# A change to a kernel

A Trainium2 kernel in raw Bass. Each change is traced through the code before it is run; then its result is given, and at the end why.

## The inputs

The reference program's inputs, by name, type and shape:

~~~text
L0_attn_x: float16 [4, 512, 512]
L0_attn_Wq: float16 [512, 512]
L0_attn_Wk: float16 [512, 128]
L0_attn_Wv: float16 [512, 128]
L0_attn_Wo: float16 [512, 512]
L0_ffn_SU_ug: float32 [512]
L0_ffn_SU_dp: float32 [2048]
L0_ffn_Wscale_ug: float32 [4096]
L0_ffn_Wscale_dp: float32 [512]
L0_ffn_W_up: float32 [2048, 512]
L0_ffn_W_gate: float32 [2048, 512]
L0_ffn_W_down: float32 [512, 2048]
L1_attn_Wq: float32 [384, 512]
L1_attn_Wk: float32 [384, 512]
L1_attn_Wv: float32 [384, 512]
L1_attn_Wo: float32 [512, 384]
L1_attn_Wb: float32 [6, 512]
L1_attn_Wa: float32 [6, 512]
L1_attn_Wg: float32 [384, 512]
L1_attn_conv_q: float32 [384, 4]
L1_attn_conv_k: float32 [384, 4]
L1_attn_conv_v: float32 [384, 4]
L1_attn_o_norm_w: float32 [64]
L1_attn_A_log: float32 [6]
L1_attn_dt_bias: float32 [6]
L1_ffn_up_weight: float32 [2048, 512]
L1_ffn_down_weight: float32 [512, 2048]
L1_ffn_up_scale: float32 [2048]
L1_ffn_down_scale: float32 [512]
L1_ffn_output_scale: float32 [1]
~~~

## The kernel

This version passes the check below. Parts that the changes do not touch are left out, as marked.

~~~python
import concourse.bass as bass
from concourse import mybir
from contextlib import ExitStack
F32 = mybir.dt.float32
F16 = mybir.dt.float16
I32 = mybir.dt.int32
ALU = mybir.AluOpType
ACT = mybir.ActivationFunctionType
AX = mybir.AxisListType
P = 128
B, T, D = 4, 512, 512
KT = D // P
TT = T // P
NT = B * TT
NH, NKV = 32, 8
G = NH // NKV
DH = D // NH
# ... lines 18 to 88 left out
def layer0(nc, d, x1_dram):
    ctx = ExitStack()
    with ctx:
        def sb(name, shape, dt):
            return ctx.enter_context(nc.sbuf_tensor(name, shape, dt))
        def sem(name):
            return ctx.enter_context(nc.semaphore(name))
        bank = [ctx.enter_context(nc.psum_tensor(f"bank{i}", [P, 512], F32)) for i in range(8)]
        SA, SB, OB, GB, MISC = bank[0:2], bank[2:4], bank[4], bank[5:7], bank[7]
        ident = sb("ident", [P, P], F16)
# ... lines 99 to 106 left out
        wo = sb("wo", [P, KT, D], F16)
# ... lines 108 to 125 left out
        st = sb("st", [P, NT, 6], F32)
        mv = sb("mv", [P, NT, 2], F32)
        sd = sb("sd", [P, NT], F32)
        rs = sb("rs", [P, NT], F32)
# ... lines 130 to 146 left out
        fd = sb("fd", [P, 2, D], F32)
        th = sb("th", [P, 2, D], F32)
# ... lines 149 to 156 left out
        S = {n: sem(n) for n in (
            "x_in0", "x_in1", "x_in2", "x_in3", "const_in", "w_in0", "w_in1", "dn_in0", "dn_in1", "proj_in", "wo_in", "had_in", "scal_in",
            "stats", "mvr", "sd_ready", "rs_ready", "xn_ready",
            "amax_ready", "amax_all", "pow_a", "pow_b", "suc_ready", "bf1", "ug_hi_ready", "sc_ready", "dbf", "dn_ready",
            "init", "slots_set", "heads_in0", "heads_in1", "heads_in2", "heads_in3",
            "sa_ps", "max_done", "sb_ps", "p_ready", "pv_done", "o_free", "rl_ready", "o_done", "oT_ready",
# ... lines 163 to 380 left out
            def scale_down(n):
                k = GO["down", n]
                v.wait_ge(S["gb_full"], k + 1)
                v.wait_ge(S["gb_took"], k)
                if n >= 2:
                    v.wait_ge(S["x1_ready"], n - 1)
                v.tensor_tensor(fd[:, n % 2, :], GB[k % 2][:, :], wsd[:, :], ALU.mult).then_inc(S["gb_took"], 1)
            def second_gate(n):
                v.wait_ge(S["th_ready"], n + 1)
                v.scalar_tensor_tensor(th[:, n % 2, :], th[:, n % 2, :], 1.0, fd[:, n % 2, :],
                                       ALU.add, ALU.mult).then_inc(S["g2_done"], 1)
            def gated(n):
                v.wait_ge(S["g2_done"], n + 1)
                v.wait_ge(S["mb_full"], MB["wo", n] + 1)
                v.scalar_tensor_tensor(fd[:, n % 2, :], MISC[:, :], 0.5, th[:, n % 2, :],
                                       ALU.mult, ALU.mult).then_inc(S["mb_took"], 1)
            def residual(n):
                v.wait_ge(S["mb_took"], MB["wo", n] + 1)
                v.wait_ge(S[f"xres_in{n % 2}"], 16 * (n // 2 + 1))
                v.tensor_tensor(x1[:, n % 2, :], fd[:, n % 2, :], xres[:, n % 2, :], ALU.add).then_inc(S["x1_ready"], 1)
# ... lines 401 to 438 left out
        def _(a):
# ... lines 440 to 454 left out
            def high_half(n):
# ... lines 456 to 459 left out
                a.activation(ug_hi[:, kt, c * 512:(c + 1) * 512], GB[k % 2][:, :], ACT.Copy,
                             scale=suc[:, p % 2, kt:kt + 1]).then_inc(S["ug_hi_ready"], 1)
            def evict_dn(n):
# ... lines 463 to 466 left out
                a.activation(dn[:, DN_HOME[ft], :], GB[k % 2][:, :], ACT.Copy,
                             scale=sudn[:, ft:ft + 1]).then_inc(S["gb_took"], 1)
# ... lines 469 to 486 left out
            def exps(n):
# ... lines 488 to 490 left out
                a.activation(probs[:, n % (2 * G), :], SB[n % 2][:, :], ACT.Exp,
                             scale=float(DH) ** -0.5).then_inc(S["p_ready"], 1)
# ... lines 493 to 540 left out
        def _(pe):
            pe.wait_ge(S["const_in"], 32)
            def turn_x(n):
                (b, kt), k = divmod(n, KT), GO["xnT", n]
                pe.wait_ge(S["xn_ready"], (b + 1) * TT)
                if k >= 2:
                    pe.wait_ge(S["gb_took"], k - 1)
                bk = GB[k % 2][:, :].bitcast(F16)
                for tt in range(TT):
                    mm = pe.transpose(bk[:, tt * P:(tt + 1) * P], xn(b)[:, tt, kt * P:(kt + 1) * P], ident[:, :])
                mm.then_inc(S["gb_full"], 1)
# ... lines 552 to 709 left out
HD = 64
LH = 6
KW = LH * HD
MT = KW // P
NM = 3 * MT
HH = 3
NW1 = 4 * KW + 2 * LH
CONV = 4
BS = 16
NB = P // BS
# ... lines 720 to 737 stand in the diff
            a += [(b, "sT")] if tt == 1 else []
            v += [(b, "KK", tt, 0), (b, "KK", tt, 1), (b, "KQ", tt, 0), (b, "KQ", tt, 1)]
        for tt in range(TT + 1):
            inv, rec = tt < TT, tt > 0
            v += inv * [(b, "X", tt, 4)]
# ... lines 743 to 759 stand in the diff
    ctx = ExitStack()
    with ctx:
        def sb(name, shape, dt=F32):
            return ctx.enter_context(nc.sbuf_tensor(name, shape, dt))
        def sem(name):
            return ctx.enter_context(nc.semaphore(name))
        vbank = [ctx.enter_context(nc.psum_tensor(f"vbank{i}", [P, 512], F32)) for i in range(3)]
        abank = [ctx.enter_context(nc.psum_tensor(f"abank{i}", [P, 512], F32)) for i in range(3)]
        fbank = [ctx.enter_context(nc.psum_tensor(f"fbank{i}", [P, 512], F32)) for i in range(2)]
        ident16 = sb("l1_ident16", [P, P], F16)
        cmat = sb("cmat", [P, 4, P])
        ident, upto, after, ones = (cmat[:, i, :] for i in range(4))
# ... lines 772 to 779 left out
        down = sb("down", [P, HT, D], F16)
        wo1 = sb("wo1", [P, MT, D])
        cw = sb("cw", [P, NM, CONV])
        usn = sb("usn", [P, HT])
        dsc = sb("dsc", [P, D])
# ... lines 785 to 794 left out
        hid = sb("hid", [P, 2, HT, T], F16)
        xT = sb("xT", [P, KT, 2, T], F16)
        st = sb("l1_st", [P, TT, 6])
        mv = sb("l1_mv", [P, TT, 2])
        rs0 = sb("rs0", [P, TT])
        rs = sb("l1_rs", [P, TT])
        pre = sb("pre", [P, 2, CONV - 1 + T])
        ca = sb("ca", [P, T])
        ct = sb("ct", [P, T])
        r32 = sb("r32", [P, T])
        sil = sb("sil", [P, NM, T])
        yT = sb("yT", [P, MT, T])
# ... lines 807 to 810 left out
        vec = sb("vec", [P, TT, 3 * LH])
# ... lines 812 to 824 left out
        tok = sb("tok", [P, 8, KW])
        Rv, Kt, V2, U, t1, gt = (tok[:, i, :] for i in (0, 1, 2, 3, 5, 6))
        outs = tok[:, 4, :], tok[:, 7, :]
        S_ = sb("S_", [P, 2, MT, HD])
# ... lines 829 to 835 stand in the diff
        silf = sil[:, :, :].rearrange("p a b -> p (a b)").bitcast(F16)
        xh = silf[:, 0:TT * D].rearrange("p (t n) -> p t n", t=TT)
        xl = silf[:, TT * D:2 * TT * D].rearrange("p (t n) -> p t n", t=TT)
        bigf = big[:, :, :, :].rearrange("p a b c -> p (a b c)")
        xb = bigf[:, 0:TT * D].rearrange("p (t n) -> p t n", t=TT)
        xs = bigf[:, TT * D:2 * TT * D].rearrange("p (t n) -> p t n", t=TT)
        wst = bigf[:, 2 * TT * D:2 * TT * D + KT * NW1].rearrange("p (k n) -> p k n", k=KT)
        tokf = tok[:, :, :].rearrange("p a b -> p (a b)")
        l_in, l_s, t_t, prod, t_n = (tokf[0:2 * SYS, i * 2 * BS * BS:(i + 1) * 2 * BS * BS].rearrange(
# ... lines 845 to 850 stand in the diff
            "pe": ["v_full", "a_full", "f_full", "down_full", "sq_used"],
            "act": ["a_took", "RT_r", "tanh_c", "tb_r", "ez_r", "lz_r", "tap", "gate_t", "osq", "th_r", "r32_r"],
            "dve": ["v_took", "st_r", "mv_r", "rs0_r", "xs_r", "xh_r", "xl_r", "conv", "sil_r", "beta_r", "az_r",
                    "spl_r", "g_r", "small_r", "gcs_r", "kS_r", "V2_r", "ssS_r", "oss_r", "or_r", "y_r", "fd_r", "g2_r",
# ... lines 855 to 859 left out
        S = {n: sem("l1_" + n) for n in sum(OWN.values(), []) + [
            "const", "w_in0", "w_in1", "wo_in", "up_in0", "up_in1", "dn_in0", "dn_in1",
            "turns", "m_h", "m_r", "m_a", "m_p", "un_r", "w1h_r", "w1l_r", "up_r", "down_r",
            "pads", "usn_r", "dsc_r", "negA_r", "onw_r"]}
        def past(eng, name, n):
            if n > 0:
                eng.wait_ge(S[name], n)
# ... lines 867 to 872 left out
        block = ctx.enter_context(nc.Block())
# ... lines 874 to 880 stand in the diff
            for t, n in ((ident16, "ident16"), (cmat, "cmat"), (rowm, "rowm"), (blocks, "blocks"), (hsel, "hsel"),
                         (cw, "cw"), (usn, "up_scale")):
# ... lines 883 to 892 left out
            for b in range(B):
# ... lines 894 to 899 left out
                def load_blocks(pair):
                    sp.wait_ge(S["lt_out"], (b * TT + 2 * pair + 2) * 16)
                    for par in range(2):
                        tt = 2 * pair + par
# ... lines 904 to 909 stand in the diff
                sp.wait_ge(S["a_took"], AI[b, "sT"] + 1)
# ... lines 911 to 927 left out
                load_blocks(1)
# ... lines 929 to 942 stand in the diff
        def _(pool):
            pool.memset(pre[:, :, 0:CONV - 1], 0.0).then_inc(S["pads"], 1)
            pool.memset(expo[:, :], -0.5).then_inc(S["pads"], 1)
            pool.memset(onec[:, :], 1.0).then_inc(S["pads"], 1)
            def rsqrt_var(n):
                pool.wait_ge(S["rs0_r"], n + 1)
                pool.tensor_tensor(rs[:, :], rs0[:, :], expo[:, 0:TT], ALU.pow).then_inc(S["rs_r"], 1)
# ... lines 950 to 958 left out
            pool.wait_ge(S["zeros"], 1)
# ... lines 960 to 968 stand in the diff
                    if tt:
                        pool.wait_ge(S["a_full"], AI[b, "DT", tt - 1, 1] + 1)
# ... lines 971 to 983 left out
                for tt in range(TT):
# ... lines 985 to 990 left out
                    if tt == TT - 3:
                        pool.memset(t_t.rearrange("p s a c -> p (s a c)"), 0.0).then_inc(S["eye_r"], 1)
# ... lines 993 to 1005 stand in the diff
                    if tt >= 2:
                        pool.wait_ge(S["v_took"], VI[b, "Z", tt - 2] + 1)
                    for i, dst in enumerate((Tm, TTm)):
                        pool.tensor_tensor(dst[tt % 2].rearrange("p h (c j) -> p h c j", c=HD // BS),
                                           Tc[i][:, tt, :, :].rearrange("p h (c j) -> p h c j", c=1).to_broadcast([P, LH, HD // BS, BS]),
                                           blocks[:, :].rearrange("p (h c j) -> p h c j", h=1, c=HD // BS).to_broadcast([P, LH, HD // BS, BS]),
                                           ALU.mult).then_inc(S["T0_r"], 1)
                onto_diagonal(0)
                for tt in range(TT + 1):
# ... lines 1015 to 1052 stand in the diff
                                apply_absolute_value=True).then_inc(S["m_h"], 1)
            v.wait_ge(S["m_h"], 2)
# ... lines 1055 to 1083 left out
            for b in range(B):
                def take(*key):
                    v.wait_ge(S["v_full"], VI[(b, *key)] + 1)
                    return vbank[VI[(b, *key)] % 3]
                def mats(bk):
                    return bk[:, 0:HH * P].rearrange("p (h c) -> p h c", h=HH)
                def conv(m):
# ... lines 1091 to 1094 left out
                    for i in range(1, CONV):
                        if i > 1:
                            v.wait_ge(S["conv"], n * (CONV - 1) + i - 1)
                        v.scalar_tensor_tensor(c[:, :], src[:, i:i + T], cw[:, cm, i:i + 1], c[:, :], ALU.mult,
                                               ALU.add).then_inc(S["conv"], 1)
                def silu(m):
                    n = b * NM + m
                    v.wait_ge(S["tanh_c"], n + 1)
# ... lines 1103 to 1109 stand in the diff
                                ab[:, :].rearrange("p (t c) -> p t c", t=1).to_broadcast([P, TT, 2 * LH]),
# ... lines 1111 to 1117 stand in the diff
                v.wait_ge(S["tb_r"], b + 1)
                v.tensor_scalar(beta, tb, 0.5, 0.5, ALU.mult, ALU.add).then_inc(S["beta_r"], 1)
# ... lines 1120 to 1129 left out
                v.tensor_scalar(ssq[:, :, 0:LH], bk[:, :, 0:LH], 4e-6, float(HD), ALU.add, ALU.mult).then_inc(S["v_took"], 1)
# ... lines 1131 to 1175 left out
                for p in range(2):
                    v.tensor_copy(gcs[64 * p:64 * p + 64, :, :], vec[64 * p:64 * p + 64, :, 2 * LH + p:3 * LH:2]).then_inc(S["gcs_r"], 1)
                v.memset(S_[:, 0, :, :], 0.0).then_inc(S["S0_r"], 1)
                invert_blocks(1)
# ... lines 1180 to 1185 stand in the diff
                    v.tensor_tensor(heads(o), heads(o), hb(os_[:, 2, :], HD), ALU.mult).then_inc(S["or_r"], 1)
                    v.wait_ge(S["or_r"], n + 1)
                    v.wait_ge(S["gw_r"], n + 1)
                    v.tensor_tensor(o, o, gt, ALU.mult).then_inc(S["y_r"], 1)
                for tt in range(TT + 1):
# ... lines 1191 to 1206 left out
                        v.tensor_tensor(T_[HD:P], bk[HD:P], hb(sn[:, tt, :], HD)[HD:P], ALU.mult).then_inc(S["v_took"], 1)
# ... lines 1208 to 1217 left out
                    if rec:
# ... lines 1219 to 1222 left out
                        for hf in range(2):
                            bk = take("S", rt, hf)[:, 0:KW].rearrange("p (i h c) -> p i h c", i=2, h=HH)
                            v.tensor_tensor(every(t1, hf), bk[:, 0], hb(nbg[:, rt, hf:LH:2], HD), ALU.mult).then_inc(S["kS_r"], 1)
# ... lines 1226 to 1231 stand in the diff
                        fill4()
                    if rec:
                        cur, nxt = rt % 2, (rt + 1) % 2
                        v.wait_ge(S["gcs_r"], (b + 1) * 2)
                        v.tensor_tensor(ssS[:, :, :], S_[:, cur, :, :], gcs[:, rt, :].rearrange("p (h c) -> p h c", c=1).to_broadcast([P, MT, HD]),
# ... lines 1237 to 1248 stand in the diff
                                        ALU.add).then_inc(S["v_took"], 1)
                        v.wait_ge(S["osq"], w + 1)
                        v.tensor_reduce(os_[:, 0, :], heads(t1), AX.X, ALU.add).then_inc(S["oss_r"], 1)
                        v.wait_ge(S["oss_r"], w * 2 + 1)
# ... lines 1253 to 1273 stand in the diff
                for kt in kts:
                    a.wait_ge(S["a_full"], AI[n, "xT", kt] + 1)
                    a.activation(xT[:, kt, :, :].rearrange("p a b -> p (a b)"), abank[AI[n, "xT", kt] % 3][:, :].bitcast(F16), ACT.Copy).then_inc(S["a_took"], 1)
# ... lines 1277 to 1285 left out
            for i in range(2):
                a.wait_ge(S[f"dn_in{i}"], 16)
                a.activation(down[:, i * HT // 2:(i + 1) * HT // 2], dnst[i], ACT.Sign).then_inc(S["down_r"], 1)
# ... lines 1289 to 1294 stand in the diff
                    return abank[AI[(b, *key)] % 3]
# ... lines 1296 to 1305 stand in the diff
                    past(a, "conv", (n - 1) * (CONV - 1) if m >= 2 else b * NM * (CONV - 1))
                    a.activation(pre[:, m % 2, CONV - 1:], take("pre", m)[:, :], ACT.Copy, scale=un[:, :]).then_inc(S["a_took"], 1)
                    a.wait_ge(S["a_took"], AI[b, "pre", m] + 1)
# ... lines 1309 to 1311 left out
                    a.activation(cas[m % 3][:, :], pre[:, m % 2, 0:T], ACT.Copy, scale=cw[:, ORDER[m], 0:1]).then_inc(S["tap"], 1)
                def tanh_conv(m):
                    n = b * NM + m
# ... lines 1315 to 1322 stand in the diff
                def decays(tt):
# ... lines 1324 to 1341 left out
                tanh_conv(7)
# ... lines 1343 to 1378 stand in the diff
                        bk = heads(take("Y", tt, 5)[:, 0:KW])
                        a.activation(T_[h2:HD, :, 0:h2], bk[h2:HD, :, 0:h2], ACT.Copy).then_inc(S["a_took"], 1)
# ... lines 1381 to 1385 left out
                        bk = heads(take("YT", tt, 5)[:, 0:KW])
                        a.activation(RT[0:h2, :, h2:HD], bk[0:h2, :, h2:HD], ACT.Copy).then_inc(S["RT_r"], 1)
                        a.activation(RT[HD:HD + h2, :, HD + h2:P], bk[HD:HD + h2, :, h2:HD], ACT.Copy).then_inc(S["a_took"], 1)
# ... lines 1389 to 1402 stand in the diff
            def turn_x(n, kts):
                for kt in kts:
# ... lines 1405 to 1411 stand in the diff
            turn_x(0, range(KT))
            for b in range(B):
                def vfill(*key):
                    n = VI[(b, *key)]
                    past(pe, "v_took", n - 2)
                    return vbank[n % 3]
                def afill(*key):
                    n = AI[(b, *key)]
                    past(pe, "a_took", n - 2)
                    return abank[n % 3]
# ... lines 1422 to 1430 left out
                def x_half(i, kt):
                    return xT[:, kt, i, :]
# ... lines 1433 to 1439 stand in the diff
                        for i in range(2):
# ... lines 1441 to 1446 stand in the diff
                def pre_tile(m):
                    bk = afill("pre", m)
                    three(bk[:, :], lambda i, kt: w1[:, i, kt, ORDER[m] * P:(ORDER[m] + 1) * P], x_half).then_inc(S["a_full"], 1)
                pre_tile(0)
                bk = vfill("bat")
                pe.wait_ge(S["a_took"], AI[b, "ba"] + 1)
                for tt in range(TT):
# ... lines 1454 to 1459 stand in the diff
                    for tt in range(TT):
                        c = tt * 2 * LH + 2 * ORDER[m]
                        mm = pe.matmul(bk[:, c:c + 2], sqf[:, tt * P:(tt + 1) * P], hsel[:, :], start=True, stop=True)
                    mm.then_inc(S["sq_used"], 1)
# ... lines 1464 to 1469 stand in the diff
                        squares(m - 3)
# ... lines 1471 to 1497 left out
                for tt in range(TT):
# ... lines 1499 to 1507 left out
                        pe.sem_inc(S["v_full"], 1)
# ... lines 1509 to 1512 left out
                    if tt == 1:
# ... lines 1514 to 1538 stand in the diff
                            pe.wait_ge(S["T0_r"], (b * TT + tt) * 2 + 1)
                        else:
                            pe.wait_ge(S["v_took"], VI[b, "Y", tt, lv - 1] + 1)
# ... lines 1542 to 1570 left out
                    if rec:
# ... lines 1572 to 1581 left out
                        for i, base in enumerate((MT, 0)):
                            for j in range(HH):
                                for hf in range(2):
                                    mm = pe.matmul(banks[hf][:, cols(i * HH + j)], head(base, hf + 2 * j, rt),
# ... lines 1586 to 1623 stand in the diff
                            q = 64 * (hh % 2)
                            mm = pe.matmul(bk[q:q + 64, (hh // 2) * HD:(hh // 2 + 1) * HD], Kt[:, hh * HD:(hh + 1) * HD],
                                           U[:, hh * HD:(hh + 1) * HD], start=True, stop=True)
                        mm.then_inc(S["v_full"], 1)
                    if inv:
                        bk = vfill("Z", tt)
                        pe.wait_ge(S["a_took"], AI[b, "YT", tt, 5] + 1)
                        pe.wait_ge(S["v_took"], VI[b, "X", tt, 6] + 1)
# ... lines 1632 to 1659 stand in the diff
    def rows(a):
# ... lines 1661 to 1669 left out
    wo = a["L0_attn_Wo"].reshape(KT, 2, G, DH, D).transpose(0, 2, 1, 3, 4)
# ... lines 1671 to 1724 left out
~~~

## The check

Each version is built for the chip and then run in the instruction-level simulator with its race detector on. The run must end, and the outputs must be finite and agree with the reference within bounds. A version can fail by a data race, a semaphore race, a deadlock, NaN or inf, wrong values, a read of memory that it has not written, or a refusal by the build. The simulator fills memory that was never written with NaN and refuses most reads of bytes that still belong to an earlier tile. The race detector takes semaphore waits and drains, with what follows from them, as order. Queue order serves between TensorE's matmuls and transposes, except in the row-tile case below; on another engine it does not order a compute instruction's write after an earlier compute instruction's read, whatever the distance. It also counts as data races, when nothing orders them, two engines on one PSUM bank and 32-partition quadrant, reads included; two matmuls from different row tiles of one tiling mode into one bank and quadrant; and two Pool instructions in which different Q7 cores both read or both write the same 16 partitions, the cores being counted from each operand's start partition. A wait on an engine's compute instruction covers its earlier compute instructions. Most reads of SBUF or PSUM bytes last written under another tensor's name are refused, padding included.

## Change 1, to the kernel above

~~~diff
--- before.py
+++ after.py
@@ -720,18 +720,15 @@
 LEVELS = (4, 5, 6)
 SYS = LH * NB
 ORDER = (3, 4, 5, 0, 1, 2, 6, 7, 8)
-UP_HEAD = 2
-UP_EARLY = 4
-UP_MID = 10
-TURNS = ((), (0,), (1,), (2, 3))
-UP_STEP = (1, 1, 1, 1, 0)
+UP_AT = ((), range(2, 4), range(4, 12), range(12, 16))
 HT = 2048 // P
 XRAISE, WRAISE = 64.0, 128.0
 def bank_order():
     v, a = [], [(0, "xT", k) for k in range(KT)]
     for b in range(B):
-        v += [(b, "bat"), (b, "ss")]
-        a += [(b, "ba")] + [(b, "pre", m) for m in range(NM - 1)] + [(b, "vec")]
+        v += [(b, "bat")] + [(b - 1, "wo", TT - 1)] * (b > 0) + [(b, "ss")]
+        a += [(b, "ba"), (b, "pre", 0)] + [(b - 1, "yT", TT - 1)] * (b > 0)
+        a += [(b, "pre", m) for m in range(1, NM - 1)] + [(b, "vec")]
         for tt in range(TT):
             a += [(b, "DT", tt, 0), (b, "DT", tt, 1)]
             a += [(b, "pre", NM - 1)] if tt == 0 else []
@@ -743,17 +740,21 @@
             v += rec * [(b, "k", tt - 1), (b, "v", tt - 1), (b, "S", tt - 1, 0), (b, "S", tt - 1, 1)]
             v += inv * [(b, "Y", tt, 4), (b, "YT", tt, 4)]
             v += rec * [(b, "gate", tt - 1)]
+            v += (tt > 2) * [(b, "wo", tt - 3)]
+            turn = tt == TT and b + 1 < B
             a += (tt > 1) * [(b, "yT", tt - 2)]
+            a += turn * [(b + 1, "xT", 0), (b + 1, "xT", 1)]
             v += inv * [(b, "X", tt, 5)]
             a += rec * [(b, "U", tt - 1)]
             a += inv * [(b, "Y", tt, 5), (b, "YT", tt, 5)]
             v += rec * [(b, "O", tt - 1)]
+            a += turn * [(b + 1, "xT", 2), (b + 1, "xT", 3)]
             v += inv * [(b, "X", tt, 6)]
             v += rec * [(b, "SU", tt - 1)]
             v += inv * [(b, "Z", tt)]
-        v += [(b, "wo", tt) for tt in range(TT)]
-        a += [(b, "yT", TT - 1)]
-        a += [(b + 1, "xT", k) for k in range(KT)] if b + 1 < B else []
+        v += [(b, "wo", TT - 2)]
+    v += [(B - 1, "wo", TT - 1)]
+    a += [(B - 1, "yT", TT - 1)]
     return {k: n for n, k in enumerate(v)}, {k: n for n, k in enumerate(a)}
 def layer1(nc, d, x1_dram, lt_dram, s_dram, t_dram, out_dram):
     VI, AI = bank_order()
@@ -829,7 +830,7 @@
         ssS = sb("ssS", [P, MT, HD])
         os_ = sb("os_", [P, 3, LH])
         res = sb("res", [P, 2, D])
-        fd, th, sqf, ba = ca, ct, yT[:, 0, :], yT[0:2 * LH, 1, :]
+        th = ct
         cas, r32s = (ca, r32, res[:, 0, :]), (r32, ct)
         Tc = [t[:, :].rearrange("p (t h c) -> p t h c", t=TT, h=LH) for t in
               (ca[:, 0:TT * LH * BS], pre[:, 0, CONV - 1:CONV - 1 + TT * LH * BS])]
@@ -845,6 +846,16 @@
             "p (s a c) -> p s a c", s=2, a=BS) for i in range(5))
         hidf = hid[:, :, :, :].rearrange("p a b c -> p (a b c)").bitcast(F32)
         upst = hidf.rearrange("p (k n) -> p k n", k=KT)
+        ROW = T // 2
+        hrows = hidf.rearrange("p (r n) -> p r n", n=ROW)
+        def gate2(tt):
+            return hrows[:, 0:8, tt * HD:(tt + 1) * HD]
+        def split(t):
+            return t.rearrange("p (r n) -> p r n", n=HD)
+        sqf = hidf[:, 30 * ROW:32 * ROW]
+        ba = hidf[0:2 * LH, 28 * ROW:30 * ROW]
+        xb1 = hidf[:, 16 * ROW:24 * ROW].rearrange("p (t n) -> p t n", t=TT)
+        XB, XS, XH, XL = (xb,) + (xb1,) * (B - 1), (xs,) + (xb1,) * (B - 1), (xh,) + (hid[:, 0, 8:12, :],) * (B - 1), (xl,) + (hid[:, 0, 12:16, :],) * (B - 1)
         dnst = [t[:, 0:HT // 2 * D].rearrange("p (k n) -> p k n", k=HT // 2) for t in
                 (sil[:, :, :].rearrange("p a b -> p (a b)"), hidf)]
         OWN = {
@@ -874,7 +885,7 @@
         @block.sync
         def _(sp):
             def load_x(n):
-                sp.dma_start(xb, x1_dram[n].rearrange("t p n -> p t n")).then_inc(S["xb_in"], 16)
+                sp.dma_start(XB[n], x1_dram[n].rearrange("t p n -> p t n")).then_inc(S["xb_in"], 16)
             load_x(0)
             for i in range(2):
                 sp.dma_start(wst[:, 2 * i:2 * i + 2], d["w1"][:, 2 * i:2 * i + 2]).then_inc(S[f"w_in{i}"], 16)
@@ -904,6 +915,11 @@
                         sp.dma_start(l_in[par * SYS:(par + 1) * SYS, pair],
                                      bass.AP(lt_dram.tensor, tt * LH * (P + 1) * P,
                                              [[BS * P + BS, SYS], [P, BS], [1, BS]])).then_inc(S[f"lt_in{pair}"], 16)
+                def store_out(n, tt):
+                    sp.wait_ge(S["out_r"], n * TT + tt + 1)
+                    sp.dma_start(out_dram[n, tt], res[:, tt % 2, :]).then_inc(S[f"out{tt % 2}"], 16)
+                if b:
+                    store_out(b - 1, TT - 1)
                 store_matrices(0)
                 store_matrices(1)
                 load_blocks(0)
@@ -929,14 +945,14 @@
                 load_residual(0)
                 load_residual(1)
                 scatter_inverses(1)
-                sp.wait_ge(S["v_took"], VI[b, "SU", TT - 1] + 1)
                 if b + 1 < B:
+                    sp.wait_ge(S["down_full"], (b + 1) * TT)
                     load_x(b + 1)
-                for tt in range(TT):
-                    sp.wait_ge(S["out_r"], b * TT + tt + 1)
-                    sp.dma_start(out_dram[b, tt], res[:, tt % 2, :]).then_inc(S[f"out{tt % 2}"], 16)
+                for tt in range(TT - 1):
+                    store_out(b, tt)
                     if tt < 2:
                         load_residual(tt + 2)
+            store_out(B - 1, TT - 1)
             sp.wait_ge(S["out0"], 16 * B * TT // 2)
             sp.wait_ge(S["out1"], 16 * B * TT // 2)
         @block.gpsimd
@@ -960,9 +976,7 @@
             pool.memset(RT[HD:P, :, 0:HD], 0.0).then_inc(S["zeros"], 1)
             def hidden(b, ht):
                 n = b * HT + ht
-                pool.wait_ge(S["r32_r"], n + 1)
-                pool.tensor_scalar(hid[:, 0, ht, :], r32s[ht % 2][:, :], 1.0, 1.0, ALU.mult, ALU.mult).then_inc(S["hid_r"], 1)
-                pool.wait_ge(S["hid_r"], 2 * n + 1)
+                pool.wait_ge(S["r32_r"], 2 * n + 2)
                 pool.tensor_tensor(hid[:, 1, ht, :], r32s[ht % 2][:, :], hid[:, 0, ht, :], ALU.subtract).then_inc(S["hid_r"], 1)
             for b in range(B):
                 def spread(tt):
@@ -993,13 +1007,11 @@
                         pool.wait_ge(S["eye_r"], b * 3 + 1)
                         for slot in range(2):
                             pool.memset(t_t[:, slot].rearrange("p a c -> p (a c)")[:, ::BS + 1], 1.0).then_inc(S["eye_r"], 1)
-                    if tt == TT - 2:
-                        for ht in range(UP_HEAD + UP_EARLY):
-                            hidden(b, ht)
+                    for ht in ((), range(2), range(2, 12), ())[tt]:
+                        hidden(b, ht)
                 k_norms()
-                for ht in range(UP_HEAD + UP_EARLY, UP_HEAD + UP_MID):
+                for ht in range(12, HT):
                     hidden(b, ht)
-                ht = UP_HEAD + UP_MID
                 def onto_diagonal(tt):
                     if tt % 2 == 0:
                         pool.wait_ge(S[f"t_in{tt // 2}"], (b + 1) * 32)
@@ -1015,38 +1027,39 @@
                     w = b * TT + tt
                     if tt + 1 < TT:
                         onto_diagonal(tt + 1)
-                    for _ in range(UP_STEP[tt]):
-                        hidden(b, ht)
-                        ht += 1
                     if tt:
                         pool.wait_ge(S["v_took"], VI[b, "gate", tt - 1] + 1)
                         pool.tensor_tensor(gt, gt, onw[:, :], ALU.mult).then_inc(S["gw_r"], 1)
                         pool.wait_ge(S["oss_r"], (w - 1) * 2 + 2)
                         pool.tensor_tensor(os_[:, 2, :], os_[:, 1, :], expo[:, 0:LH], ALU.pow).then_inc(S["orn_r"], 1)
-                if b + 1 < B:
-                    rsqrt_var(b + 1)
+                    if tt == 1 and b + 1 < B:
+                        rsqrt_var(b + 1)
         @block.vector
         def _(v):
-            def layernorm(n):
+            def x_stats(n):
                 v.wait_ge(S["xb_in"], (n + 1) * 16)
                 for tt in range(TT):
-                    v.bn_stats(st[:, tt, :], xb[:, tt, :]).then_inc(S["st_r"], 1)
+                    v.bn_stats(st[:, tt, :], XB[n][:, tt, :]).then_inc(S["st_r"], 1)
                 v.wait_ge(S["st_r"], (n + 1) * TT)
                 for tt in range(TT):
                     v.bn_aggr(mv[:, tt, :], st[:, tt, :]).then_inc(S["mv_r"], 1)
                 v.wait_ge(S["mv_r"], (n + 1) * TT)
                 v.tensor_scalar(rs0[:, :], mv[:, :, 1], 1e-5, XRAISE ** -2, ALU.add, ALU.mult).then_inc(S["rs0_r"], 1)
+            def x_scale(n, tts):
                 v.wait_ge(S["rs_r"], n + 1)
-                for tt in range(TT):
-                    v.tensor_scalar(xs[:, tt, :], xb[:, tt, :], mv[:, tt, 0:1], rs[:, tt:tt + 1], ALU.subtract,
+                for tt in tts:
+                    v.tensor_scalar(XS[n][:, tt, :], XB[n][:, tt, :], mv[:, tt, 0:1], rs[:, tt:tt + 1], ALU.subtract,
                                     ALU.mult).then_inc(S["xs_r"], 1)
-                for tt in range(TT):
+            def x_split(n, tts):
+                for tt in tts:
                     v.wait_ge(S["xs_r"], n * TT + tt + 1)
-                    v.tensor_copy(xh[:, tt, :], xs[:, tt, :]).then_inc(S["xh_r"], 1)
-                for tt in range(TT):
+                    v.tensor_copy(XH[n][:, tt, :], XS[n][:, tt, :]).then_inc(S["xh_r"], 1)
+                for tt in tts:
                     v.wait_ge(S["xh_r"], n * TT + tt + 1)
-                    v.tensor_tensor(xl[:, tt, :], xs[:, tt, :], xh[:, tt, :], ALU.subtract).then_inc(S["xl_r"], 1)
-            layernorm(0)
+                    v.tensor_tensor(XL[n][:, tt, :], XS[n][:, tt, :], XH[n][:, tt, :], ALU.subtract).then_inc(S["xl_r"], 1)
+            x_stats(0)
+            x_scale(0, range(TT))
+            x_split(0, range(TT))
             for i in range(2):
                 v.wait_ge(S[f"w_in{i}"], 16)
                 v.tensor_reduce(am[:, 2 * i:2 * i + 1], wst[:, 2 * i:2 * i + 2], AX.XY, ALU.max,
@@ -1103,7 +1116,23 @@
                     v.scalar_tensor_tensor(sil[:, ORDER[m], :], ct[:, :], 1.0, cas[m % 3][:, :], ALU.add, ALU.mult).then_inc(S["sil_r"], 1)
                 def small(n):
                     v.wait_ge(S["small_r"], b * 5 + n)
-                past(v, "out_r", b * TT)
+                def scale_down(tt):
+                    w = b * TT + tt
+                    v.wait_ge(S["down_full"], w + 1)
+                    v.tensor_tensor(gate2(tt), split(fbank[tt % 2][:, :]), split(dsc[:, :]), ALU.mult).then_inc(S["fd_r"], 1)
+                def second_gate(tt):
+                    w = b * TT + tt
+                    v.wait_ge(S["th_r"], w + 1)
+                    v.scalar_tensor_tensor(gate2(tt), split(th[:, :]), 1.0, gate2(tt), ALU.add, ALU.mult).then_inc(S["g2_r"], 1)
+                def gated(n, tt):
+                    k = VI[n, "wo", tt]
+                    v.wait_ge(S["v_full"], k + 1)
+                    v.wait_ge(S["g2_r"], n * TT + tt + 1)
+                    v.scalar_tensor_tensor(gate2(tt), split(vbank[k % 3][:, :]), 0.5, gate2(tt), ALU.mult, ALU.mult).then_inc(S["v_took"], 1)
+                def residual(n, tt):
+                    v.wait_ge(S["v_took"], VI[n, "wo", tt] + 1)
+                    v.wait_ge(S[f"res_in{tt % 2}"], (n * 2 + tt // 2 + 1) * 16)
+                    v.tensor_tensor(split(res[:, tt % 2, :]), gate2(tt), split(res[:, tt % 2, :]), ALU.add).then_inc(S["out_r"], 1)
                 conv(0)
                 bk = take("bat")
                 v.tensor_tensor(z[:, :, :], bk[:, 0:TT * 2 * LH].rearrange("p (t c) -> p t c", t=TT),
@@ -1111,7 +1140,11 @@
                                 ALU.add).then_inc(S["v_took"], 1)
                 v.wait_ge(S["v_took"], VI[b, "bat"] + 1)
                 v.scalar_tensor_tensor(az, z[:, :, LH:], -1.0, z[:, :, LH:], ALU.mult, ALU.min).then_inc(S["az_r"], 1)
+                if b:
+                    gated(b - 1, TT - 1)
                 conv(1)
+                if b:
+                    residual(b - 1, TT - 1)
                 silu(0)
                 conv(2)
                 silu(1)
@@ -1180,6 +1213,10 @@
                 v.wait_ge(S["rn_r"], b + 1)
                 v.scalar_tensor_tensor(rvs, beta, 0.5, rn, ALU.mult, ALU.mult).then_inc(S["small_r"], 1)
                 small(5)
+                scale_down(0)
+                scale_down(1)
+                second_gate(0)
+                second_gate(1)
                 def finish(rt):
                     n, o = b * TT + rt, outs[rt % 2]
                     v.wait_ge(S["orn_r"], n + 1)
@@ -1226,6 +1263,10 @@
                             v.tensor_tensor(every(o1, hf), bk[:, 1], hb(vec[:, rt, hf:LH:2], HD), ALU.mult).then_inc(S["v_took"], 1)
                         v.wait_ge(S["kS_r"], (w + 1) * 2)
                         v.tensor_tensor(V2, t1, Rv, ALU.add).then_inc(S["V2_r"], 1)
+                        if rt == 0:
+                            second_gate(2)
+                        if rt == 1 and b + 1 < B:
+                            x_scale(b + 1, range(0, 2))
                         if rt:
                             finish(rt - 1)
                     if inv:
@@ -1237,12 +1278,24 @@
                                         ALU.mult).then_inc(S["ssS_r"], 1)
                         v.wait_ge(S["gate_t"], w + 1)
                         v.scalar_tensor_tensor(gt, gt, 1.0, take("gate", rt)[:, 0:KW], ALU.add, ALU.mult).then_inc(S["v_took"], 1)
+                    if tt > 2:
+                        gated(b, tt - 3)
                     if inv:
                         corner5()
+                    if tt == 1:
+                        second_gate(3)
+                    if tt == 2 and b + 1 < B:
+                        x_scale(b + 1, range(2, 4))
+                    if tt == 3 and b + 1 < B:
+                        x_split(b + 1, range(2, 4))
+                    if tt > 2:
+                        residual(b, tt - 3)
                     if rec:
                         v.tensor_tensor(o1, take("O", rt)[:, 0:KW], o1, ALU.add).then_inc(S["v_took"], 1)
                     if inv:
                         corner6()
+                    if tt == 0:
+                        scale_down(2)
                     if rec:
                         v.wait_ge(S["ssS_r"], w + 1)
                         v.tensor_tensor(S_[:, nxt, :, :], take("SU", rt)[:, 0:MT * HD].rearrange("p (h c) -> p h c", h=MT), ssS[:, :, :],
@@ -1253,21 +1306,17 @@
                         v.tensor_tensor(os_[:, 1, :], os_[:, 0, :], e5[:, rt, :], ALU.add).then_inc(S["oss_r"], 1)
                     if inv:
                         v.tensor_copy(RT[0:HD, :, HD:P], heads(take("Z", tt)[:, 0:KW])[0:HD]).then_inc(S["v_took"], 1)
+                    if tt == 0:
+                        scale_down(3)
+                    if tt == 1 and b + 1 < B:
+                        x_stats(b + 1)
+                    if tt == 2 and b + 1 < B:
+                        x_split(b + 1, range(0, 2))
+                gated(b, TT - 2)
                 finish(TT - 1)
-                if b + 1 < B:
-                    layernorm(b + 1)
-                for tt in range(TT):
-                    w = b * TT + tt
-                    v.wait_ge(S["down_full"], w + 1)
-                    past(v, "out_r", w)
-                    v.tensor_tensor(fd[:, :], fbank[tt % 2][:, :], dsc[:, :], ALU.mult).then_inc(S["fd_r"], 1)
-                    v.wait_ge(S["th_r"], w + 1)
-                    v.scalar_tensor_tensor(th[:, :], th[:, :], 1.0, fd[:, :], ALU.add, ALU.mult).then_inc(S["g2_r"], 1)
-                    v.wait_ge(S["g2_r"], w + 1)
-                    v.scalar_tensor_tensor(fd[:, :], take("wo", tt)[:, :], 0.5, th[:, :], ALU.mult, ALU.mult).then_inc(S["v_took"], 1)
-                    v.wait_ge(S["v_took"], VI[b, "wo", tt] + 1)
-                    v.wait_ge(S[f"res_in{tt % 2}"], (b * 2 + tt // 2 + 1) * 16)
-                    v.tensor_tensor(res[:, tt % 2, :], fd[:, :], res[:, tt % 2, :], ALU.add).then_inc(S["out_r"], 1)
+                residual(b, TT - 2)
+            gated(B - 1, TT - 1)
+            residual(B - 1, TT - 1)
         @block.scalar
         def _(a):
             def turn_x(n, kts):
@@ -1289,6 +1338,8 @@
             a.wait_ge(S["pads"], 3)
             a.wait_ge(S["un_r"], 2)
             a.wait_ge(S["usn_r"], 1)
+            a.wait_ge(S["up_r"], 2)
+            a.wait_ge(S["down_r"], 2)
             for b in range(B):
                 def take(*key):
                     a.wait_ge(S["a_full"], AI[(b, *key)] + 1)
@@ -1296,10 +1347,23 @@
                 def hidden(ht):
                     n = b * HT + ht
                     a.wait_ge(S["f_full"], n + 1)
-                    past(a, "hid_r", (n - 1) * 2 if ht >= 2 else b * HT * 2)
+                    past(a, "hid_r", n - 1 if ht >= 2 else b * HT)
                     if ht < 2:
                         a.wait_ge(S["sil_r"], (b + 1) * NM)
+                    if ht == 0:
+                        past(a, "out_r", b * TT)
                     a.activation(r32s[ht % 2][:, :], fbank[ht % 2][:, :], ACT.Relu, scale=usn[:, ht:ht + 1]).then_inc(S["r32_r"], 1)
+                    a.activation(hid[:, 0, ht, :], fbank[ht % 2][:, :], ACT.Relu, scale=usn[:, ht:ht + 1]).then_inc(S["r32_r"], 1)
+                def down_tanh(tt):
+                    w = b * TT + tt
+                    a.wait_ge(S["fd_r"], w + 1)
+                    a.wait_ge(S["hid_r"], (b + 1) * HT)
+                    past(a, "g2_r", w)
+                    a.activation(split(th[:, :]), gate2(tt), ACT.Tanh, scale=0.5).then_inc(S["th_r"], 1)
+                def evict_y(n, rt):
+                    k = AI[n, "yT", rt]
+                    a.wait_ge(S["a_full"], k + 1)
+                    a.activation(yT[:, :, rt * P:(rt + 1) * P], abank[k % 3][:, 0:KW].rearrange("p (m c) -> p m c", m=MT), ACT.Copy).then_inc(S["a_took"], 1)
                 a.activation(ba, take("ba")[0:2 * LH, :], ACT.Copy, scale=un[0:2 * LH, :]).then_inc(S["a_took"], 1)
                 def evict_pre(m):
                     n = b * NM + m
@@ -1315,8 +1379,10 @@
                     a.wait_ge(S["conv"], (n + 1) * (CONV - 1))
                     past(a, "sil_r", n)
                     a.activation(ct[:, :], cas[m % 3][:, :], ACT.Tanh, scale=0.5).then_inc(S["tanh_c"], 1)
-                past(a, "out_r", b * TT)
+                past(a, "T0_r", b * TT * 2)
                 evict_pre(0)
+                if b:
+                    evict_y(b - 1, TT - 1)
                 evict_pre(1)
                 def three_mats(dst, fn, *key):
                     a.activation(dst[:, key[-1]:LH:2, :], take(*key)[:, 0:HH * P].rearrange("p (h c) -> p h c", h=HH), fn).then_inc(S["a_took"], 1)
@@ -1343,36 +1409,34 @@
                 decays(1)
                 tanh_conv(8)
                 a.activation(sT[:, :], take("sT")[0:TT * LH, 0:P], ACT.Copy).then_inc(S["a_took"], 1)
+                hidden(0)
+                hidden(1)
                 decays(2)
-                for ht in range(UP_HEAD + UP_EARLY):
+                for ht in range(2, 12):
                     hidden(ht)
                 decays(3)
-                for ht in range(UP_HEAD + UP_EARLY, UP_HEAD + UP_MID):
+                for ht in range(12, HT):
                     hidden(ht)
-                ht = UP_HEAD + UP_MID
-                def evict_y(rt):
-                    a.activation(yT[:, :, rt * P:(rt + 1) * P], take("yT", rt)[:, 0:KW].rearrange("p (m c) -> p m c", m=MT), ACT.Copy).then_inc(S["a_took"], 1)
+                down_tanh(0)
+                down_tanh(1)
                 for tt in range(TT + 1):
                     inv, rec = tt < TT, tt > 0
                     rt = tt - 1
                     w = b * TT + rt
-                    ups = UP_STEP[tt]
                     if tt > 1:
-                        evict_y(tt - 2)
+                        evict_y(b, tt - 2)
                     if rec:
                         if rt == 0:
                             a.wait_ge(S["t_out"], (b + 1) * 64)
                         past(a, "y_r", w)
                         a.wait_ge(S["v_full"], VI[b, "gate", rt] + 1)
                         a.activation(gt, vbank[VI[b, "gate", rt] % 3][:, 0:KW], ACT.Tanh, scale=unh[:, :]).then_inc(S["gate_t"], 1)
-                    if ups:
-                        hidden(ht)
-                        ht += 1
+                    if tt == TT and b + 1 < B:
+                        turn_x(b + 1, range(0, 2))
                     if rec:
                         a.activation(U, take("U", rt)[:, 0:KW], ACT.Copy).then_inc(S["a_took"], 1)
-                    if ups > 1:
-                        hidden(ht)
-                        ht += 1
+                    if tt == 1:
+                        down_tanh(3)
                     if inv:
                         T_, TT_ = Tm[tt % 2], TTm[tt % 2]
                         h2 = HD // 2
@@ -1389,14 +1453,11 @@
                     if rec:
                         a.wait_ge(S["v_took"], VI[b, "O", rt] + 1)
                         a.activation(t1, outs[rt % 2], ACT.Square).then_inc(S["osq"], 1)
-                evict_y(TT - 1)
-                for tt in range(TT):
-                    w = b * TT + tt
-                    a.wait_ge(S["fd_r"], w + 1)
-                    past(a, "v_took", VI[b, "wo", tt - 1] + 1 if tt else VI[b, "bat"])
-                    a.activation(th[:, :], fd[:, :], ACT.Tanh, scale=0.5).then_inc(S["th_r"], 1)
-                    if b + 1 < B:
-                        turn_x(b + 1, TURNS[tt])
+                    if tt == 0:
+                        down_tanh(2)
+                    if tt == TT and b + 1 < B:
+                        turn_x(b + 1, range(2, 4))
+            evict_y(B - 1, TT - 1)
         @block.tensor
         def _(pe):
             pe.wait_ge(S["const"], 16 * 12)
@@ -1405,7 +1466,7 @@
                     past(pe, "a_took", AI[n, "xT", kt] - 2)
                     pe.wait_ge(S["xl_r"], (n + 1) * TT)
                     bk = abank[AI[n, "xT", kt] % 3][:, :].bitcast(F16)
-                    for i, t in enumerate((xh, xl)):
+                    for i, t in enumerate((XH[n], XL[n])):
                         for tt in range(TT):
                             mm = pe.transpose(bk[:, i * T + tt * P:i * T + (tt + 1) * P], t[:, tt, kt * P:(kt + 1) * P], ident16[:, :])
                     mm.then_inc(S["a_full"], 1)
@@ -1433,7 +1494,7 @@
                 def up_tile(ht):
                     n = b * HT + ht
                     if ht >= 2:
-                        pe.wait_ge(S["r32_r"], n - 1)
+                        pe.wait_ge(S["r32_r"], 2 * (n - 1))
                     else:
                         past(pe, "fd_r", b * TT)
                     for kt in range(KT):
@@ -1441,6 +1502,36 @@
                             mm = pe.matmul(fbank[ht % 2][:, :], up[:, kt, ht * P:(ht + 1) * P], x_half(i, kt),
                                            start=kt == 0 and i == 0, stop=kt == KT - 1 and i == 1)
                     mm.then_inc(S["f_full"], 1)
+                def down_part(tt, piece):
+                    w = b * TT + tt
+                    if piece == 0:
+                        if tt < 2:
+                            pe.wait_ge(S["r32_r"], (b + 1) * HT * 2)
+                            pe.wait_ge(S["hid_r"], (b + 1) * HT)
+                        else:
+                            pe.wait_ge(S["fd_r"], w - 1)
+                    for ht in range(4 * piece, 4 * piece + 4):
+                        for i in range(2):
+                            mm = pe.matmul(fbank[tt % 2][:, :], hid[:, i, ht, tt * P:(tt + 1) * P], down[:, ht, :],
+                                           start=ht == 0 and i == 0, stop=ht == HT - 1 and i == 1)
+                    if piece == 3:
+                        mm.then_inc(S["down_full"], 1)
+                def turn_y(n, rt):
+                    k = AI[n, "yT", rt]
+                    past(pe, "a_took", k - 2)
+                    pe.wait_ge(S["y_r"], n * TT + rt + 1)
+                    for m in range(MT):
+                        mm = pe.transpose(abank[k % 3][:, m * P:(m + 1) * P], outs[rt % 2][:, m * P:(m + 1) * P], ident)
+                    mm.then_inc(S["a_full"], 1)
+                def project_out(n, tt):
+                    k = VI[n, "wo", tt]
+                    past(pe, "v_took", k - 2)
+                    if n == 0:
+                        pe.wait_ge(S["wo_in"], 16)
+                    pe.wait_ge(S["a_took"], AI[n, "yT", tt] + 1)
+                    for m in range(MT):
+                        mm = pe.matmul(vbank[k % 3][:, :], yT[:, m, tt * P:(tt + 1) * P], wo1[:, m, :], start=m == 0, stop=m == MT - 1)
+                    mm.then_inc(S["v_full"], 1)
                 bk = afill("ba")
                 pe.wait_ge(S["a_took"], AI[b, "xT", KT - 1] + 1)
                 three(bk[0:2 * LH, :], lambda i, kt: w1[:, i, kt, 4 * KW:NW1], x_half, True).then_inc(S["a_full"], 1)
@@ -1454,6 +1545,8 @@
                     mm = pe.matmul(bk[:, tt * 2 * LH:(tt + 1) * 2 * LH], ba[:, tt * P:(tt + 1) * P], ident[0:2 * LH, 0:2 * LH],
                                    start=True, stop=True)
                 mm.then_inc(S["v_full"], 1)
+                if b:
+                    turn_y(b - 1, TT - 1)
                 def squares(m):
                     pe.wait_ge(S["sq_r"], b * 2 * MT + m + 1)
                     bk = vbank[VI[b, "ss"] % 3]
@@ -1464,6 +1557,8 @@
                     return mm
                 for m in range(1, 6):
                     pre_tile(m)
+                    if m == 1 and b:
+                        project_out(b - 1, TT - 1)
                     if m >= 3:
                         if m == 3:
                             vfill("ss")
@@ -1514,25 +1609,17 @@
                         bk = afill("sT")
                         pe.wait_ge(S["small_r"], b * 5 + 3)
                         pe.transpose(bk[0:TT * LH, 0:P], sn.rearrange("p t h -> p (t h)"), ident).then_inc(S["a_full"], 1)
-                    if tt == 2:
-                        pe.wait_ge(S["down_r"], 2)
-                        for ht in range(UP_HEAD, UP_HEAD + UP_EARLY):
-                            up_tile(ht)
-                for ht in range(UP_HEAD + UP_EARLY, UP_HEAD + UP_MID):
-                    up_tile(ht)
-                ht = UP_HEAD + UP_MID
-                def turn_y(rt):
-                    bk = afill("yT", rt)
-                    pe.wait_ge(S["y_r"], b * TT + rt + 1)
-                    for m in range(MT):
-                        mm = pe.transpose(bk[:, m * P:(m + 1) * P], outs[rt % 2][:, m * P:(m + 1) * P], ident)
-                    mm.then_inc(S["a_full"], 1)
+                    for ht in UP_AT[tt]:
+                        up_tile(ht)
+                pe.wait_ge(S["down_r"], 2)
+                for tt in range(2):
+                    for piece in range(4):
+                        down_part(tt, piece)
                 for tt in range(TT + 1):
                     inv, rec = tt < TT, tt > 0
                     T_, TT_ = Tm[tt % 2], TTm[tt % 2]
                     rt = tt - 1
                     w = b * TT + rt
-                    ups = UP_STEP[tt]
                     def product_X(lv):
                         bk = vfill("X", tt, lv)
                         if lv == LEVELS[0]:
@@ -1586,38 +1673,49 @@
                                                    S_[rows(hf), rt % 2, j, :], start=True, stop=True)
                                     if i and j == HH - 1:
                                         mm.then_inc(S["v_full"], 1)
+                    if tt == 0:
+                        down_part(2, 0)
                     if inv:
                         products_Y(4)
+                    if tt == 0:
+                        down_part(2, 1)
                     if tt > 1:
-                        turn_y(tt - 2)
+                        turn_y(b, tt - 2)
                     if rec:
                         rk = slice(rt * P, (rt + 1) * P)
                         bk = vfill("gate", rt)
                         three(bk[:, 0:KW], lambda i, kt: xT[:, kt, i, rk], lambda j, kt: w1[:, j, kt, 3 * KW:4 * KW]).then_inc(S["v_full"], 1)
-                    if ups:
-                        up_tile(ht)
-                        ht += 1
+                    if tt == TT and b + 1 < B:
+                        turn_x(b + 1, range(0, 2))
+                    if tt > 2:
+                        project_out(b, tt - 3)
                     if inv:
                         product_X(5)
+                    if tt == 0:
+                        down_part(2, 2)
                     if rec:
                         bk = afill("U", rt)
                         pe.wait_ge(S["V2_r"], w + 1)
                         for hh in range(LH):
                             mm = pe.matmul(bk[:, hh * HD:(hh + 1) * HD], RT[:, hh, :], V2[:, hh * HD:(hh + 1) * HD], start=True, stop=True)
                         mm.then_inc(S["a_full"], 1)
-                    if ups > 1:
-                        up_tile(ht)
-                        ht += 1
                     if inv:
                         products_Y(5)
+                    if tt == 0:
+                        down_part(2, 3)
                     if rec:
                         bk = vfill("O", rt)
                         pe.wait_ge(S["a_took"], AI[b, "U", rt] + 1)
                         for hh in range(LH):
                             mm = pe.matmul(bk[:, hh * HD:(hh + 1) * HD], BT[rt][:, hh, :], U[:, hh * HD:(hh + 1) * HD], start=True, stop=True)
                         mm.then_inc(S["v_full"], 1)
+                    if tt == TT and b + 1 < B:
+                        turn_x(b + 1, range(2, 4))
                     if inv:
                         product_X6()
+                    if tt == 0:
+                        down_part(3, 0)
+                        down_part(3, 1)
                     if rec:
                         bk = vfill("SU", rt)
                         for hh in range(LH):
@@ -1632,28 +1730,13 @@
                         for hh in range(LH):
                             mm = pe.matmul(bk[rows(0), cols(hh)], T_[rows(1), hh, :], RT[rows(1), hh, HD:P], start=True, stop=True)
                         mm.then_inc(S["v_full"], 1)
-                for tt in range(TT):
-                    w = b * TT + tt
-                    if tt < 2:
-                        pe.wait_ge(S["r32_r"], (b + 1) * HT)
-                    else:
-                        pe.wait_ge(S["fd_r"], w - 1)
-                    pe.wait_ge(S["hid_r"], (b + 1) * HT * 2)
-                    for ht in range(HT):
-                        for i in range(2):
-                            mm = pe.matmul(fbank[tt % 2][:, :], hid[:, i, ht, tt * P:(tt + 1) * P], down[:, ht, :],
-                                           start=ht == 0 and i == 0, stop=ht == HT - 1 and i == 1)
-                    mm.then_inc(S["down_full"], 1)
                     if tt == 0:
-                        turn_y(TT - 1)
-                        pe.wait_ge(S["wo_in"], 16)
-                    bk = vfill("wo", tt)
-                    pe.wait_ge(S["a_took"], AI[b, "yT", TT - 1] + 1)
-                    for m in range(MT):
-                        mm = pe.matmul(bk[:, :], yT[:, m, tt * P:(tt + 1) * P], wo1[:, m, :], start=m == 0, stop=m == MT - 1)
-                    mm.then_inc(S["v_full"], 1)
-                    if b + 1 < B:
-                        turn_x(b + 1, TURNS[tt])
+                        down_part(3, 2)
+                        down_part(3, 3)
+                project_out(b, TT - 2)
+                if b + 1 == B:
+                    turn_y(b, TT - 1)
+                    project_out(b, TT - 1)
 def host_layout(i):
     import numpy as np
     c = np.ascontiguousarray
~~~

### Trace

1. Hunks in order.
   - Constants: `UP_HEAD`, `UP_EARLY`, `UP_MID`, `TURNS` and `UP_STEP` go; `UP_AT` comes.
   - `bank_order`: "wo", "yT" and next-batch "xT" move.
   - Aliases: `fd` goes, `th = ct`; `sqf`, `ba`, `gate2`, `xb1`, `XH` and `XL` go into `hid`.
   - SP: `load_x` waits on `down_full`; the last store of a batch moves into the next batch.
   - Pool: `hidden` makes only the low half; `rsqrt_var` moves to tt==1.
   - DVE: layernorm splits in three; the output tail is spread over the tt loop.
   - ACT: `hidden` writes twice; `down_tanh` and `evict_y(n, rt)` are new, with new waits before the batch loop.
   - PE: `down_part`, `turn_y`, `project_out` and new places for `up_tile`.

2. Geometry. `hid` is 2·16·512 fp16 = 32 KiB, or 8192 fp32. Row r of 256 fp32 is `hid[:, r//16, r%16, :]`. `gate2(tt)` is rows 0..7, fp32 columns 64tt..64tt+63, so half 0, ht 0..7, tokens 128tt..128tt+127. `xb1` is rows 16..23 (half 1, ht 0..7, 2048 fp32 = TT·D). `ba` is rows 28-29 and `sqf` rows 30-31. `XH` and `XL` are half 0, ht 8..11 and 12..15. These are disjoint, and all lie under the name `hid`. `split` gives [P,8,64] on both sides, a legal DVE shape, with 4-byte dtypes at PSUM.

3. VI order at a batch start: bat, wo(b-1,3), ss. PE fills bat, runs `project_out(b-1,3)` after `pre_tile(1)`, and calls `vfill("ss")` at m==3. DVE takes bat, then `gated(b-1,3)`. AI order: ba, pre0, yT, pre1. PE and ACT both follow it. Inside the loop: gate, wo(tt-3), X5, O, X6, SU, Z. PE and DVE agree. At tt=3 it is wo 0, at tt=4 wo 1, then wo 2 after the loop. AI at tt=4: yT2, xT0, xT1, U, xT2, xT3; PE and ACT agree. Each fill waits for count k-2, so entry k-3 of the same bank has been taken.

4. Can `hidden` overwrite a live `r32s` slot? Pool increments `hid_r` once per ht. ACT at ht=2 of batch 0 waits 1, so Pool's ht 0 is done; ht=15 waits 14, so ht 13 is done. Pool waits `2 * n + 2`, both activations. PE `up_tile(2)` waits 2, `up_tile(15)` waits 28, so ht 13 has been read from its fbank. The down start waits 32(b+1) and 16(b+1). The counts fit.

5. Does the interleave lock? PE at tt=1 runs sT, then `up_tile(2)`, needing `hidden(0)`; ACT runs it right after evicting sT. Pool at tt=1 needs `hidden(0)` and `hidden(1)`, whose `hid_r` wait asks only for the previous batch's count. `hidden(2)` follows `decays(2)`, whose matrices PE issues before `up_tile(4)`, which needs `hidden(2)`. At tt=3 `up_tile(12)` needs `hidden(10)`, before `decays(3)`; `up_tile(14)` needs `hidden(12)`, after it. `hidden(0)` also needs `sil_r` at NM; the place of `silu(8)` in DVE is left out, as are `up_tile(0)` and `up_tile(1)`.

6. Gate chain. PE does down 0 and 1 before the loop. DVE `scale_down(0)` and `(1)` give `fd_r` 1 and 2; ACT tanh 0, DVE `second_gate(0)`, then tanh 1 after `g2_r` 1. `down_part(2,0)` waits `fd_r` 1, and `down_part(3,0)` waits 2. `scale_down(2)` sits after corner6 at tt=0 and `down_part(2,3)` is issued before `product_X6`, so no cycle. ACT `down_tanh(3)` at tt=1 waits `g2_r` 3 from `second_gate(2)`, which DVE runs right after V2, before anything needing Y5. `second_gate(3)` comes later. No circle.

7. Does `gate2(tt)` clobber hidden values still to be multiplied? `scale_down(tt)` waits `down_full` w+1, and only tile tt reads those tokens. Pool's reads of half 0 are behind `hid_r`, which PE waited for. Same-engine read-backs: `second_gate` has `th_r`, behind `fd_r`; `gated` has `g2_r`; `residual` has the wo `v_took`. `th` is `ct`: tanh 0 waits all 16 `hid_r`, and the next batch's `tanh_conv(0)` waits `conv`, which DVE increments after `second_gate(3)`.

8. Next x. SP waits `down_full` 4(b+1), so half 1 is free before the DMA into `xb1`. `x_stats` runs at tt=1 after `xb_in`; Pool's `rsqrt_var` is at its tt=1 end, after its gate work; `x_scale(0..1)` at DVE tt=2 waits `rs_r`. Pool has already done `onto_diagonal(2)` by then, so DVE's earlier work at tt=2 is fed. `xs_r` reaches n·4+4 in tile order; splits of tiles 0-1 wait n·4+1 and +2, tiles 2-3 wait +3 and +4 at tt=3. In-place scaling reads and writes the same elements in one instruction. PE `turn_x` at tt=4 waits `xl_r` 4(n+1).

9. May ACT overwrite `xT` in tt=4 while batch b still uses it? The last reader, the gate product with `rk` of tile 3, is issued before `turn_x`. The Trainium skill's TensorE page says matmuls complete in program order, and ACT waits for `a_full` of the later transpose. Closed.

10. Reuse by the next batch. `ba` is written after PE's later "ba" product, past all down parts. In batch 0 `up_r` 2 and `down_r` 2 protect the staging bytes. PE's bat reads of `ba` and squares reads of `sqf` precede the up tiles whose outputs Pool writes over them (`hid[:, 1, 12..15]`). `hidden(0)` waits `out_r` 4b, so `residual(b-1,3)` has read `gate2`. `XH` and `XL` are read by PE before those up tiles.

11. Removed waits. `out_r` before `evict_pre(0)` protected `fd`=`ca`; now `ca` and `pre` hold only `Tc`, and `T0_r` 8b covers Pool's reads. DVE's own `out_r` wait protected the old tail; `conv(0)` now waits on ACT's new taps. SP's SU wait protected `big`, which x no longer enters for n≥1. `residual(b-1,3)` touches `res[:, 1]`, while `cas[2]` is `res[:, 0]`. The waits on stores before the tap into `res[:, 0]` and in `load_residual` are left out; the store counts per parity are unchanged.

12. `outs[1]` is tok slot 7, fp32 columns 2688 up; the solver buffers cover 5·512 = 2560, so y tile 3 survives until `turn_y(b-1,3)` in the next batch. `yT` slices no longer share bytes with `ba` or `sqf`. The last batch runs `turn_y`, `project_out`, `evict_y`, `gated`, `residual` and `store_out` for tile 3 once each.

13. Weighing: no printed line gives a fault. The riskiest new access is the DMA into `xb1` over the low half of the hidden values, closed by `sp.wait_ge(S["down_full"], (b + 1) * TT)`; next is `hidden(0)` over `gate2`, closed by `past(a, "out_r", b * TT)`. The remaining risk is a cycle or store race through left-out lines. The forecast is a pass.

Verdict before the run: it passes the check (chance of passing: 77 in 100).

### Result

The version passed the check. It also gave the right result on a Trainium2 chip.

## Why change 1 passed

A near version failed with a data race:

~~~text
RaceCondition: Single-core race (core 0)
WRITE(hid) without proper synchronization with prior op READ(hid) which is Activation instruction #696, but this WRITE is only synchronized with Activation instructions through #695.
Prior Instruction I-12422 : ACT Activation wait:S[l1_up_in1]>=16 out=[dt.float16@up_set+4096:[[8192, 128], [1, 4096]]] in=[dt.float32@hid_set+4096:[[8192, 128], [1, 4096]], 0, 1, 0] func=ActivationFunctionType.Sign  update:S[l1_up_r]++1
[cut]
~~~

From that version to this one:

~~~diff
--- before.py
+++ after.py
@@ -1339,4 +1339,6 @@
             a.wait_ge(S["un_r"], 2)
             a.wait_ge(S["usn_r"], 1)
+            a.wait_ge(S["up_r"], 2)
+            a.wait_ge(S["down_r"], 2)
             for b in range(B):
                 def take(*key):
~~~

The change moves `ba` from `yT` to `hidf[0:2 * LH, 28 * ROW:30 * ROW]`. With `ROW` = 256 that is fp32 columns 7168 to 7679 of `hid`. In batch 0 those bytes still hold staged weights: `upst` is all of `hidf`, and the read in the message, at `hid_set+4096` with 4096 elements, covers columns 4096 to 8191.

ACT reads them with a Sign activation and soon afterwards writes `ba`, its first printed write into `hid` in the batch loop. The check states that queue order on such an engine does not order a write after an earlier read. `a.wait_ge(S["up_r"], 2)` before the batch loop supplies the order.

The near version lacks this line. Its message names the Sign that does `update:S[l1_up_r]++1` as the unordered read, synchronized only through #695. The writing instruction is cut; the `ba` eviction is likely. `sqf`, columns 7680 to 8191, lies in the same read.

`a.wait_ge(S["down_r"], 2)` does the same for `dnst[1]`, columns 0 to 4095, where `hidden` now has ACT write `hid[:, 0, ht, :]`. Before the change `ba` and `sqf` lay in `yT` and Pool alone wrote the hidden values, so ACT had no such write. The near version on a chip: not run.

The trace in hindsight. The forecast was right. Step 10 decided it: "In batch 0 `up_r` 2 and `down_r` 2 protect the staging bytes" is the near version's fault and its cure, though it did not split the two waits by column range or name the read each covers. Step 13 ranked the DMA into `xb1` and `hidden(0)` as riskiest and did not rank this one.

Step 11 has false words: "now `ca` and `pre` hold only `Tc`". `ca` is also `cas[0]`, and `pre` also holds the convolution inputs.

Steps 5 and 11 rested on left-out lines: the places of `silu(8)`, `up_tile(0)` and `up_tile(1)`, and the store waits in `load_residual`. The pass settles those doubts for the simulator; the chip run gave the right result.

To carry over. When scratch tiles move onto a buffer that once staged weights, list the staging reads by column range and find, for each engine that now writes there, a wait that covers the last of them, even when reader and writer are both ACT.
